# A change to a kernel

A Trainium2 kernel in raw Bass for eight cores. Each change is traced through the code before it is run; then its result is given, and at the end why.

## The inputs

The reference program's inputs, by name, type and shape, before any split over the cores:

~~~text
L0_attn_T: float32 [4, 4096, 1024]
L0_attn_norm_scale: float32 [1024]
L0_attn_in_w: float32 [2048, 1024]
L0_attn_in_b: float32 [2048]
L0_attn_dw_w: float32 [1024, 1, 3]
L0_attn_dw_b: float32 [1024]
L0_attn_pw_w: float32 [1024, 1024]
L0_attn_pw_b: float32 [1024]
L0_attn_f_win: float32 [64, 1024]
L0_attn_f_wout: float32 [1024, 64]
L0_attn_f_logA: float32 [64]
L0_attn_f_B: float32 [64]
L0_attn_f_C: float32 [64]
L0_attn_f_logdt: float32 []
L0_attn_b_win: float32 [64, 1024]
L0_attn_b_wout: float32 [1024, 64]
L0_attn_b_logA: float32 [64]
L0_attn_b_B: float32 [64]
L0_attn_b_C: float32 [64]
L0_attn_b_logdt: float32 []
L0_attn_out_w: float32 [1024, 1024]
L0_attn_out_b: float32 [1024]
L0_ffn_w1: float32 [1024, 4096]
L0_ffn_b1: float32 [4096]
L0_ffn_w2: float32 [4096, 1024]
L0_ffn_b2: float32 [1024]
~~~

## The kernel

This version passes the check below. Parts that the changes do not touch are left out, as marked.

~~~python
import itertools
import numpy as np
from contextlib import ExitStack
import concourse.bass as bass
import concourse.mybir as mybir
from concourse.bass_utils import run_bass_kernel_spmd
F32 = mybir.dt.float32
AF = mybir.ActivationFunctionType
ALU = mybir.AluOpType
NT, NOUT = 2114, 2048
D, DC, HC = 1024, 8, 32
GROUPS = [(0, 530), (530, 1058), (1058, 1586), (1586, 2114), (1536, 2048), (1024, 1536), (512, 1024), (0, 512)]
NQ, NP = 8, 4
GW, HW = 530, 265
CH = 4
LNS = [("ln1", 0), ("ln1", 1), ("ln2", 0), ("ln1", 2), ("ln2", 1), ("ln1", 3), ("ln2", 2), ("ln2", 3),
       ("ln3", 4), ("ln3", 5), ("ln3", 6), ("ln3", 7)]
Z_SLOTS = (6, 7, 8, 9, 10, 13, 14, 15)
WOUT_SLOTS = (9, 10, 13, 15)
ENDED = ((0, 1, 4, 5), (2, 3, 6, 7))
SB1, SB2, SINB, SINX, SPWB, SOUTB, SDW, SDWB, SNS = 0, 32, 40, 48, 56, 64, 72, 96, 104
SLOGA, SBP, SCP, SLOGDT = 112, 113, 114, 115
SPRM, SPBZ, SRC, SCON = 116, 136, 152, 168
NS = 172
COL_ABAR, COL_BBAR = SPRM + 3, SPRM + 15
O_XB = [0, DC * GW]
O_TN = 2 * DC * GW
O_LNX = O_TN + DC * (GW + 2)
O_LNT = O_LNX + DC * GW
O_H = O_LNT + 16 * HW
O_HT = O_H + DC * GW
O_W = O_HT + 16 * HW
WS = 7 * 512
O_SIDE = O_W + 4 * WS
O_DATA = O_SIDE + 2 * 1024
O_LN = O_DATA + NT + 2
O_GT = O_LN + 5 * GW
POOL_W = O_GT + 2 * GW
P_PW, P_INX, P_WOC = O_H, O_XB[1], O_GT
P_VT, P_WJ, P_WIN, P_WT = O_W + 2 * WS, O_W + 3 * WS, O_SIDE, O_SIDE + 1024
A11, A12, A21, A22, S1, S2, S4 = (512 * i for i in range(7))
S3 = A21
PRODUCTS = {1: (A11, ("b", 0, 0)), 6: (S2, ("t", 1)), 5: (S1, ("t", 0)), 7: (S3, ("t", 2)),
            2: (A12, ("b", 1, 0)), 4: (A22, ("t", 3)), 3: (S4, ("b", 1, 1))}
ORDER = (1, 6, 5, 2, 7, 3, 4)
BANK = {1: 0, 2: 0, 6: 2, 7: 2, 4: 2, 5: 4, 3: 4}
def half(q):
    return (GROUPS[q][1] - GROUPS[q][0]) // 2
def zhalf(g):
    return (min(GROUPS[g][1], NOUT) - GROUPS[g][0]) // 2
def ln2_in(q):
    return LNS.index(("ln2", q - 1)) if 0 < q < NP else None
def ln_next(q):
    return None if q in (NP - 1, NQ - 1) else LNS.index(("ln1" if q < NP else "ln3", q + 1))
def after_slot(q, t):
    i, j = ln2_in(q), ln_next(q)
    if i is not None and t == 1:
        yield ("mean", i)
    if i is not None and t == 2:
        yield ("msq", i)
    if 0 < q < NP and t == 5:
        yield ("v", q - 1)
# ... lines 63 to 68 left out
    if j is not None and t == 11:
        yield ("mean", j)
    if j is not None and t == 12:
        yield ("msq", j)
def between_passes():
    g, q = NP - 1, NP
    for m in range(DC):
        yield ("z", g - 1, m)
        if m == 2:
            yield ("mean", LNS.index(("ln2", g)))
        if m == 3:
            yield ("msq", LNS.index(("ln2", g)))
    yield ("v", g)
    for m in range(DC):
        yield ("z", g, m)
    for of in ((q, 0), (q, 1), (q, 2), (q + 1, 0), (q + 1, 1), (q + 1, 2), (q, 3), (q + 1, 3)):
        yield ("wout",) + of
    for m in range(DC):
        yield ("ow", q, m)
    for m in range(DC):
        yield ("ow", q + 1, m)
        if m == 1:
            yield ("mean", LNS.index(("ln3", q)))
        if m == 2:
            yield ("msq", LNS.index(("ln3", q)))
def build_nc():
    nc = bass.Bass("TRN2", target_bir_lowering=False)
    dram = lambda n, s, k: nc.dram_tensor(n, s, F32, kind=k).ap()
    ap_in = dram("T_fm", [D, NT], "ExternalInput")
    ap_smalls = dram("smalls", [128, NS], "ExternalInput")
    ap_w1 = dram("w1s", [CH, 4, 128, 2048], "ExternalInput")
    ap_w2 = dram("w2s", [CH, 4, 128, 2048], "ExternalInput")
    ap_wz = dram("wz_r", [DC, 128, 1024], "ExternalInput")
    ap_ow = dram("ow_r", [DC, 128, 1024], "ExternalInput")
    ap_inx = dram("in_wx", [D, D], "ExternalInput")
    ap_pw = dram("pw_w", [D, D], "ExternalInput")
    ap_win = dram("win_cat", [D, 128], "ExternalInput")
    ap_woc = dram("wout_cat", [128, D], "ExternalInput")
    ap_out = dram("out_fm", [D, NOUT], "ExternalOutput")
    ap_xsc = dram("x_sc", [D, NOUT], "Internal")
    ap_gsc = dram("gate_sc", [DC, 128, NOUT], "Internal")
    ap_vsc = dram("vt_sc", [3, 128, 1024], "Internal")
    ap_csc = dram("woc_sc", [128, 1024], "Internal")
    ap_wsc = dram("w_sc", [16, 2, 128, WS], "Internal")
    with ExitStack() as es:
        pool = es.enter_context(nc.sbuf_tensor("pool", [128, POOL_W], F32))
        SM = es.enter_context(nc.sbuf_tensor("smalls_s", [128, NS], F32))
        ONESD = es.enter_context(nc.sbuf_tensor("ones_d", [128, 128], F32))
        PS = es.enter_context(nc.psum_tensor("ps", [128, 8, 512], F32))
        sem = lambda n: es.enter_context(nc.semaphore(n))
        small_in, win_in, inx_in, ones = sem("small_in"), sem("win_in"), sem("inx_in"), sem("ones")
        pw_in = [sem("pw_in%d" % k) for k in range(DC)]
        x_in = [sem("x_in0"), sem("x_in1")]
        w_in, combined = [sem("w_in%d" % i) for i in range(4)], sem("combined")
        w_out = [sem("w_out%d" % i) for i in range(4)]
        side_in = [sem("side_in0"), sem("side_in1")]
        prm_a, prm_v = sem("prm_a"), sem("prm_v")
        fold_mm, fold_ev, vt_ev, con_ev = sem("fold_mm"), sem("fold_ev"), sem("vt_ev"), sem("con_ev")
        vt_out, woc_in, woc_ok, woc_out = sem("vt_out"), sem("woc_in"), sem("woc_ok"), sem("woc_out")
        up_mm, up_cp, up_ev, gelu, ht_ok = sem("up_mm"), sem("up_cp"), sem("up_ev"), sem("gelu"), sem("ht_ok")
        doubled, down_mm, down_ev = sem("doubled"), sem("down_mm"), sem("down_ev")
        vtap_mm, aux_mm = sem("vtap_mm"), sem("aux_mm")
        squared, sq_sum = sem("squared"), sem("sq_sum")
        mean_cp, var_ev, var_rec, root, v_ev = sem("mean_cp"), sem("var_ev"), sem("var_rec"), sem("root"), sem("v_ev")
        lnx_ok, lnt_ok, tn_ok, x2_ok = sem("lnx_ok"), sem("lnt_ok"), sem("tn_ok"), sem("x2_ok")
        gate_ok, gate_out = sem("gate_ok"), [sem("gate_out0"), sem("gate_out1")]
        gate_in, yg = [sem("gate_in%d" % i) for i in range(8)], sem("yg")
        scanned, x3_ok, x_out, halved, out_done = sem("scanned"), sem("x3_ok"), sem("x_out"), sem("halved"), sem("out_done")
        block = es.enter_context(nc.Block())
        def pv(off, w):
            return pool[:, off:off + w]
        def sc(col, n=1):
            return SM[:, col:col + n]
        def xk(q, k, n=None):
            return pv(O_XB[q % 2] + k * GW, 2 * half(q) if n is None else n)
        def tiles(off, first, n, h, w):
            a = pool[:, off + first * GW:off + (first + n) * GW].rearrange("p (k t) -> p k t", k=n)
            return a[:, :, h * w:(h + 1) * w]
        def combos(off, j, first, n, w):
            o = off + (4 * j + first) * HW
            return pool[:, o:o + n * HW].rearrange("p (k t) -> p k t", k=n)[:, :, :w]
        def moving(off_b, off_t, operand, k, n):
            if operand[0] == "b":
                return pv(off_b + (4 * operand[1] + k) * GW + operand[2] * n, n)
            return pv(off_t + (4 * operand[1] + k) * HW, n)
        def tn_place(g):
            return O_H if g == NP - 1 else O_TN
        def tn(g, k, a, w):
            return pv(tn_place(g) + k * (GW + 2) + 2 + a, w)
        def yg_place(q):
            return O_H + DC * (GW + 2) if q == NP + 1 else O_TN
        def gates_place(q, m):
            return {NP: O_LNX, NP + 1: O_LNT}[q] + 1024 * m if q < NP + 2 else O_GT
        def lnb(j, w):
            return pv(O_LN + j * GW, w)
        def pair(b, n):
            return PS[:, b:b + 2, :n]
        def two(ap):
            return ap.rearrange("p (h n) -> p h n", h=2)
        def gt(s, w):
            return pv(O_GT + (s % 2) * GW, w)
        order = [("mean", 0), ("msq", 0)]
        aux_bank, aux_before = {("mean", 0): 6, ("msq", 0): 4}, {("mean", 0): None, ("msq", 0): None}
        held = {6: ("mean", 0)}
        for q in range(NQ):
            for t in range(16):
# ... lines 175 to 193 left out
        def side_user_done(e, block):
            kind, q, m = block
            if kind == "vt":
                e.wait_ge(vtap_mm, 3 * q + m + 1)
            elif kind == "woc":
                e.wait_ge(aux_mm, aux_count["wout", NP + 1 if q == NP else q, 3])
            else:
                e.wait_ge(aux_mm, aux_count[block])
        def read_out(e, what):
            kind, *of = what
            if kind == "main":
                e.wait_ge(down_ev, 9 * (8 * NP - 1) + {0: 6, 2: 9, 4: 8}[of[0]])
            elif kind == "mean":
                e.wait_ge(mean_cp, of[0] + 1)
            elif kind == "msq":
                e.wait_ge(var_ev, of[0] + 1)
            elif kind == "v":
# ... lines 211 to 217 left out
        def aux_done(e, *what):
            e.wait_ge(aux_mm, aux_count[what])
        @block.sync
        def _(e):
            side_of = {b: n for n, b in enumerate(side_blocks)}
            def load(q, src):
                a, b = GROUPS[q]
                to = pv(O_XB[q % 2], DC * GW).rearrange("p (k t) -> p k t", k=DC)[:, :, :b - a]
                e.dma_start(out=to, in_=src[:, a:b].rearrange("(k p) t -> p k t", p=128)).then_inc(x_in[q % 2], 16)
            def load_pair(q, t):
                c, s = t // 4, 16 * q + t
                src = ap_w1 if t % 4 < 2 else ap_w2
                if s >= 2:
                    u, v = divmod(s - 2, 4)
                    if v < 2:
                        e.wait_ge(up_mm, 7 * (2 * u + v + 1))
                    else:
                        e.wait_ge(down_mm, 7 * (2 * u + v - 1))
                for p in range(2):
                    n = 2 * (s % 2) + p
                    if q == 0:
                        if s >= 2:
                            e.wait_ge(w_out[n], 16 * (s // 2))
                        e.dma_start(out=pv(O_W + n * WS, 2048), in_=src[c, 2 * (t % 2) + p]).then_inc(w_in[n], 16)
                    else:
                        if s < 18:
                            e.wait_ge(w_out[n], 16 * 8)
                        e.dma_start(out=pv(O_W + n * WS, WS), in_=ap_wsc[t, p]).then_inc(w_in[n], 16)
            def load_side(kind, q, m):
                n = side_of[kind, q, m]
                if n >= 2:
                    side_user_done(e, side_blocks[n - 2])
                src = ap_csc if kind == "woc" else {"vt": ap_vsc, "z": ap_wz, "ow": ap_ow}[kind][m]
                e.dma_start(out=pv(O_SIDE + (n % 2) * 1024, 1024), in_=src).then_inc(side_in[n % 2], 16)
            def store_x2(g):
                a, w = GROUPS[g][0], 2 * zhalf(g)
                for k in range(DC):
                    e.wait_ge(x2_ok, DC * g + k + 1)
                    e.dma_start(out=ap_xsc[k * 128:(k + 1) * 128, a:a + w], in_=xk(g, k, w)).then_inc(x_out, 16)
            def store_out(q):
                a, b = GROUPS[q]
                for n, m in enumerate(ENDED[0] + ENDED[1]):
                    e.wait_ge(halved, DC * (q - NP) + n + 1)
                    e.dma_start(out=ap_out[m * 128:(m + 1) * 128, a:b], in_=xk(q, m)).then_inc(out_done, 16)
            e.dma_start(out=sc(0, NS), in_=ap_smalls).then_inc(small_in, 16)
            e.dma_start(out=pv(P_WIN, 1024).rearrange("p (k n) -> p k n", k=DC),
                        in_=ap_win.rearrange("(k p) n -> p k n", p=128)).then_inc(win_in, 16)
            for k in range(DC):
                e.dma_start(out=pv(P_PW + k * 1024, 1024), in_=ap_pw[k * 128:(k + 1) * 128, :]).then_inc(pw_in[k], 16)
            load(0, ap_in)
            for k in range(DC):
                e.dma_start(out=pv(P_INX + k * 1024, 1024), in_=ap_inx[k * 128:(k + 1) * 128, :]).then_inc(inx_in, 16)
            load_pair(0, 0)
            e.wait_ge(woc_ok, 1)
            e.dma_start(out=ap_csc, in_=pv(P_WOC, 1024)).then_inc(woc_out, 16)
            e.wait_ge(vt_ev, DC)
            for j in range(3):
                e.dma_start(out=ap_vsc[j].rearrange("p (k n) -> p k n", k=DC),
                            in_=pv(P_VT, 3072).rearrange("p (k j n) -> p k j n", k=DC, j=3)[:, :, j, :]).then_inc(vt_out, 16)
            e.wait_ge(vt_out, 48)
            e.wait_ge(woc_out, 16)
            e.wait_ge(con_ev, 1)
            load_pair(0, 1)
            load(1, ap_in)
            for q in range(NQ):
                for t in range(16):
                    if q % NP or t >= 2:
                        load_pair(q, t)
                    if t == 2 and q > NP:
                        store_out(q - 1)
                        if q + 1 < NQ:
                            e.wait_ge(out_done, 16 * DC * (q - NP))
                            load(q + 1, ap_xsc)
                    if t == 6 and 0 < q < NP:
                        load_side("vt", q - 1, 2)
                    if t == 8 and 0 < q < NP:
                        store_x2(q - 1)
                        if q + 1 < NP:
                            e.wait_ge(x_out, 16 * DC * q)
                            load(q + 1, ap_in)
                    for what in after_slot(q, t):
# ... lines 299 to 343 left out
        def _(e):
            next_side = itertools.count()
            def side():
                n = next(next_side)
                e.wait_ge(side_in[n % 2], 16 * (n // 2 + 1))
                return O_SIDE + (n % 2) * 1024
            def stat(what, i):
                n, b = half(LNS[i][1]), aux_bank[what, i]
                e.wait_ge(sq_sum, DC * (i + 1))
                src = lnb(0 if what == "mean" else 1, 2 * n)
                e.matmul(PS[:, b, :n], ONESD[:, :], src[:, :n], start=True, stop=True)
                e.matmul(PS[:, b + 1, :n], ONESD[:, :], src[:, n:], start=True, stop=True).then_inc(aux_mm, 1)
            def v_tile(g):
                b, n = aux_bank["v", g], half(g)
                e.wait_ge(tn_ok, DC * (g + 1))
                for j in range(3):
                    w = side()
                    for h in range(2):
                        for k in range(DC):
                            mm = e.matmul(PS[:, b + h, :n], pv(w + k * 128, 128), tn(g, k, h * n - 2 + j, n),
                                          start=j + k == 0, stop=j == 2 and k == DC - 1)
                    mm.then_inc(vtap_mm, 1)
            def z_tile(g, m):
                w, b, n = side(), aux_bank["z", g, m], zhalf(g)
                e.wait_ge(tn_ok, DC * (g + 1))
                for h in range(2):
                    for k in range(DC):
                        mm = e.matmul(PS[:, b + h, :n], pv(w + k * 128, 128), tn(g, k, h * n, n),
                                      start=k == 0, stop=k == DC - 1)
                mm.then_inc(aux_mm, 1)
            woc = {}
            def wout_tile(q, m):
                b, n, of = aux_bank["wout", q, m], 2 * half(q), max(q, NP + 1)
                if of not in woc:
                    woc[of] = side()
                e.wait_ge(scanned, 2)
                for h in range(2):
                    mm = e.matmul(PS[:, b + h, :n], pv(woc[of] + (2 * m + h) * 128, 128),
                                  pv(O_DATA + 1 + GROUPS[q][0], n), start=True, stop=True)
                mm.then_inc(aux_mm, 1)
            def ow_tile(q, m):
                w, b, n = side(), aux_bank["ow", q, m], 2 * half(q)
                e.wait_ge(yg, max(yg_count[q, j] for j in range(4)))
                for k in range(DC):
                    mm = e.matmul(PS[:, b, :n], pv(w + k * 128, 128), pv(yg_place(q) + k * 512, n),
                                  start=k == 0, stop=k == DC - 1)
                mm.then_inc(aux_mm, 1)
            def aux(what):
                if aux_before[what]:
                    read_out(e, aux_before[what])
                kind, *of = what
                if kind in ("mean", "msq"):
                    stat(kind, *of)
                else:
                    {"v": v_tile, "z": z_tile, "wout": wout_tile, "ow": ow_tile}[kind](*of)
            def product(p, s, n, off_b, off_t, done):
                which, operand = PRODUCTS[p]
                for i in range(2):
                    for k in range(4):
                        mm = e.matmul(PS[:, BANK[p] + i, :n], pv(O_W + (2 * (s % 2) + i) * WS + which + k * 128, 128),
                                      moving(off_b, off_t, operand, k, n), start=p in (1, 6, 5) and k == 0,
                                      stop=k == 3, skip_group_check=True)
                mm.then_inc(done, 1)
            def banks_free(p, q, t):
                up, r = t % 4 < 2, t % 4
                u = 8 * q + 2 * (t // 4) + r % 2
                if p in (7, 2, 4, 3):
                    if up and p == 2:
                        e.wait_ge(up_cp, u + 1)
                    elif up:
                        e.wait_ge(up_ev, 5 * u + {7: 1, 3: 2, 4: 3}[p])
                    else:
                        e.wait_ge(down_ev, 9 * u + {2: 3, 7: 4, 3: 5, 4: 7}[p])
                elif q == 0 and t == 0:
                    e.wait_ge(*{1: (vt_ev, 6), 6: (vt_ev, 8), 5: (con_ev, 1)}[p])
                elif q == NP and t == 0:
                    read_out(e, main_after[BANK[p]])
                elif r in (1, 2):
                    v = u - 1 if r == 1 else u + 1
                    if p == 1:
                        e.wait_ge(gelu, 8 * v + 2)
                    else:
                        e.wait_ge(up_ev, 5 * v + {6: 5, 5: 4}[p])
                else:
                    e.wait_ge(down_ev, 9 * (u - 1) + {1: 6, 6: 9, 5: 8}[p])
            e.wait_ge(ones, 1)
            e.wait_ge(win_in, 16)
            for k in range(DC):
                e.wait_ge(pw_in[k], 16)
                for d in range(DC):
                    mm = e.matmul(PS[:, d, :128], pv(P_PW + k * 1024 + d * 128, 128), pv(P_WIN + k * 128, 128),
                                  start=k == 0, stop=k == DC - 1, skip_group_check=True)
            mm.then_inc(fold_mm, 1)
            e.wait_ge(fold_ev, DC)
            aux(("mean", 0))
            aux(("msq", 0))
            e.wait_ge(inx_in, 16 * DC)
            for d in range(DC):
                if d >= 4:
                    e.wait_ge(vt_ev, d - 3)
                for k in range(DC):
                    mm = e.matmul(PS[:, d % 4, :384], pv(P_INX + k * 1024 + d * 128, 128), pv(P_WJ + k * 384, 384),
                                  start=k == 0, stop=k == DC - 1)
                mm.then_inc(fold_mm, 1)
            e.wait_ge(var_ev, 1)
            e.wait_ge(prm_v, 3)
            for k in range(DC):
                e.matmul(PS[:, 5, :2], pv(P_WT + k * 128, 128), sc(SRC + 2 * k, 2), start=k == 0, stop=False)
            for k in range(DC):
                mm = e.matmul(PS[:, 5, :2], pv(P_WIN + k * 128, 128), sc(SPBZ + 2 * k, 2), start=False, stop=k == DC - 1)
            mm.then_inc(fold_mm, 1)
            for q in range(NQ):
                n = half(q)
                for t in range(16):
                    s, r, up = 16 * q + t, t % 4, t % 4 < 2
                    u = 8 * q + 2 * (t // 4)
                    off_b, off_t, done = (O_LNX, O_LNT, up_mm) if up else (O_H, O_HT, down_mm)
                    e.wait_ge(w_in[2 * (s % 2)], 16 * (s // 2 + 1))
                    e.wait_ge(w_in[2 * (s % 2) + 1], 16 * (s // 2 + 1))
                    for p in ORDER:
                        if r == 2:
                            if p in (1, 2, 3):
                                e.wait_ge(gelu, 8 * u + 8 + {1: 2, 3: 4, 2: 8}[p])
                            else:
                                e.wait_ge(ht_ok, 4 * u + 4 + {5: 1, 6: 2, 7: 3, 4: 4}[p])
                        elif t == 0 and p == 1:
                            e.wait_ge(lnx_ok, DC * (q + 1))
                        elif t == 0 and p == 6:
                            e.wait_ge(lnt_ok, 8 * (q + 1))
                        if p == 6:
                            e.wait_ge(combined, min(2 * s, 30) + 2)
                        banks_free(p, q, t)
                        product(p, s, n, off_b, off_t, done)
                    for what in after_slot(q, t):
                        aux(what)
                if q == NP - 1:
                    for what in between_passes():
                        aux(what)
        @block.scalar
        def _(e):
            def act(out, in_, func, **kw):
                e.drain()
                return e.activation(out=out, in_=in_, func=func, **kw)
            def squares(i, ks):
                name, q = LNS[i]
                for k in ks:
                    n = DC * i + k
                    if k == 0:
                        if i and LNS[i - 1][0] == "ln2":
                            e.wait_ge(x2_ok, DC * (LNS[i - 1][1] + 1))
                        elif i:
                            e.wait_ge(var_ev, i)
                        if name == "ln1":
                            e.wait_ge(x_in[q % 2], 16 * (q // 2 + 1))
                        elif name == "ln2":
                            e.wait_ge(down_ev, 72 * (q + 1))
                    if k >= 2:
                        e.wait_ge(sq_sum, n - 1)
                    if name == "ln3":
                        e.wait_ge(x3_ok, DC * (q - NP) + k + 1)
                    act(lnb(2 + k % 2, 2 * half(q)), xk(q, k), AF.Square,
                        scale=0.5 if name == "ln2" else 1.0).then_inc(squared, 1)
            def mean_out(i):
                n, s = half(LNS[i][1]), 0.5 if LNS[i][0] == "ln2" else 1.0
                aux_done(e, "mean", i)
                b = aux_bank["mean", i]
                act(two(lnb(4, 2 * n)), pair(b, n), AF.Copy, scale=s)
                act(two(lnb(2, 2 * n)), pair(b, n), AF.Square, scale=s).then_inc(mean_cp, 1)
            roots_before = [sum(2 if n == "ln2" else 1 for n, _ in LNS[:i]) for i in range(len(LNS))]
            def root1(i):
                w = 2 * half(LNS[i][1])
                e.wait_ge(var_rec, roots_before[i] + 1)
                act(lnb(1, w), lnb(1, w), AF.Sqrt).then_inc(root, 1)
            def root2(i):
                w = 2 * half(LNS[i][1])
                e.wait_ge(var_rec, roots_before[i] + 2)
                act(lnb(2, w), lnb(0, w), AF.Sqrt).then_inc(root, 1)
            def gate(g, m):
                n, s = zhalf(g), DC * g + m
                aux_done(e, "z", g, m)
                if s >= 2:
                    e.wait_ge(gate_out[s % 2], 16 * (s // 2))
                else:
                    e.wait_ge(woc_out, 16)
                act(two(gt(s, 2 * n)), pair(aux_bank["z", g, m], n), AF.Sigmoid, bias=sc(SINB + m)).then_inc(gate_ok, 1)
                e.wait_ge(gate_ok, s + 1)
                a = GROUPS[g][0]
                e.dma_start(out=ap_gsc[m, :, a:a + 2 * n], in_=gt(s, 2 * n)).then_inc(gate_out[s % 2], 16)
            def gates_stored(s):
                e.wait_ge(gate_out[0], 16 * (s // 2))
                e.wait_ge(gate_out[1], 16 * (s // 2))
            def load_gates(q, m):
                a, b = GROUPS[q]
                if q >= NP + 2 and yg_count[q, m] > 9:
                    e.wait_ge(yg, yg_count[q, m] - 1)
                e.dma_start(out=pv(gates_place(q, m), 1024).rearrange("p (m t) -> p m t", m=2),
                            in_=ap_gsc[2 * m:2 * m + 2, :, a:b].rearrange("m p t -> p m t")).then_inc(gate_in[4 * (q % 2) + m], 16)
            def halve(q, r):
                e.wait_ge(down_ev, 9 * (8 * q + 7 + r))
                for m in ENDED[r]:
                    act(xk(q, m), xk(q, m), AF.Copy, scale=0.5).then_inc(halved, 1)
            P = SPRM
            e.dma_start(out=pv(P_WOC, 1024), in_=ap_woc).then_inc(woc_in, 16)
            e.wait_ge(small_in, 16)
            act(sc(P + 0), sc(SLOGDT), AF.Exp)
            act(sc(P + 1), sc(SLOGA), AF.Exp).then_inc(prm_a, 1)
            e.wait_ge(prm_v, 1)
            act(sc(P + 3), sc(P + 2), AF.Exp, scale=-1.0).then_inc(prm_a, 1)
            squares(0, range(DC))
            mean_out(0)
            for d in range(DC):
                e.wait_ge(fold_mm, d + 2)
                act(pv(P_VT + d * 384, 384), PS[:, d % 4, :384], AF.Copy).then_inc(vt_ev, 1)
                if d == 0:
                    root1(0)
            for q in range(NQ):
                n = half(q)
                i, j = ln2_in(q), ln_next(q)
                for t in range(16):
                    c, r = t // 4, t % 4
                    for what in (after_slot(q, t - 1) if t else after_slot(q - 1, 15) if q else ()):
                        if what[0] == "z":
                            gate(*what[1:])
                        elif what[0] == "mean":
                            mean_out(what[1])
                    if t == 0 and q > NP:
                        halve(q - 1, 1)
                    if t == 0 and i is not None:
                        squares(i, (0, 1))
                    if r < 2:
                        u = 8 * q + 2 * c + r
                        f = 2 * r
                        e.wait_ge(up_mm, 7 * u + 1)
                        act(tiles(O_H, 4 + f, 2, 0, n), pair(0, n), AF.Copy).then_inc(up_cp, 1)
                        if t == 0 and i is not None:
                            squares(i, (2, 3, 4, 5, 6))
                        if t == 13 and j is not None:
                            root1(j)
                        e.wait_ge(up_mm, 7 * u + 4)
                        for p in range(2):
                            act(pv(O_H + (f + p) * GW, n), PS[:, p, :n], AF.Gelu, bias=sc(SB1 + 8 * c + f + p)).then_inc(gelu, 1)
                        for m, h, ready in ((4, 1, 3), (0, 1, 4), (4, 0, 5)):
                            e.wait_ge(up_ev, 5 * u + ready)
                            for p in range(2):
                                of = pv(O_H + (m + f + p) * GW + h * n, n)
                                act(of, of, AF.Gelu, bias=sc(SB1 + 8 * c + m + f + p)).then_inc(gelu, 1)
                    if t == 0:
                        if i is not None:
                            squares(i, (7,))
                        e.wait_ge(lnx_ok, DC * (q + 1))
                        for k in range(DC):
                            act(xk(q, k), xk(q, k), AF.Identity, scale=2.0, bias=sc(SB2 + k)).then_inc(doubled, 1)
                    if t == 3 and i is not None:
                        root1(i)
# ... lines 598 to 604 left out
                if q == NP - 1:
                    i = LNS.index(("ln2", q))
                    squares(i, range(DC))
                    for m in range(3):
                        gate(q - 1, m)
                    mean_out(i)
                    gate(q - 1, 3)
                    root1(i)
# ... lines 613 to 626 left out
                    squares(i, range(DC))
                    mean_out(i)
                    root1(i)
            halve(NQ - 1, 1)
        @block.vector
        def _(e):
            def tt(out, a, b, op):
                e.drain()
                return e.tensor_tensor(out=out, in0=a, in1=b, op=op)
            def ts(out, a, s1, s2, op0, op1):
                e.drain()
                return e.tensor_scalar(out=out, in0=a, scalar1=s1, scalar2=s2, op0=op0, op1=op1)
            def stt(out, a, s, b, op0, op1):
                e.drain()
                return e.scalar_tensor_tensor(out=out, in0=a, scalar=s, in1=b, op0=op0, op1=op1)
            def recip(out, a):
                e.drain()
                return e.reciprocal(out=out, in_=a)
            def sums(i, ks):
                name, q = LNS[i]
                w = 2 * half(q)
                if name == "ln1" and ks[0] == 0:
                    e.wait_ge(x_in[q % 2], 16 * (q // 2 + 1))
                for k in ks:
                    if k == 1:
                        tt(lnb(0, w), xk(q, 0), xk(q, 1), ALU.add)
                    elif k > 1:
                        tt(lnb(0, w), lnb(0, w), xk(q, k), ALU.add)
                    e.wait_ge(squared, DC * i + k + 1)
                    s = lnb(2 + k % 2, w)
                    if k == 0:
                        ts(lnb(1, w), s, 1.0, 0.0, ALU.mult, ALU.add).then_inc(sq_sum, 1)
                    else:
                        tt(lnb(1, w), lnb(1, w), s, ALU.add).then_inc(sq_sum, 1)
            roots_before = [sum(2 if n == "ln2" else 1 for n, _ in LNS[:i]) for i in range(len(LNS))]
            def variance(i):
                n = half(LNS[i][1])
                w = 2 * n
                aux_done(e, "msq", i)
                e.wait_ge(mean_cp, i + 1)
                tt(two(lnb(0, w)), pair(aux_bank["msq", i], n), two(lnb(2, w)), ALU.subtract).then_inc(var_ev, 1)
                if LNS[i][0] != "ln2":
                    ts(lnb(0, w), lnb(0, w), 1e-5, 0.0, ALU.add, ALU.add)
                    recip(lnb(1, w), lnb(0, w)).then_inc(var_rec, 1)
                else:
                    ts(lnb(3, w), lnb(0, w), 1e-5, 0.0, ALU.add, ALU.add)
                    recip(lnb(1, w), lnb(3, w))
                    tt(lnb(2, w), lnb(0, w), lnb(1, w), ALU.mult).then_inc(var_rec, 1)
            def second_factor(i):
                w = 2 * half(LNS[i][1])
                ts(lnb(3, w), lnb(2, w), 1e-6, 0.0, ALU.add, ALU.add)
                recip(lnb(0, w), lnb(3, w)).then_inc(var_rec, 1)
            def normalize(i, ks):
                q = LNS[i][1]
                w = 2 * half(q)
                if ks[0] == 0:
                    e.wait_ge(root, roots_before[i] + 1)
                    if q:
                        e.wait_ge(up_mm, 56 * q)
                for k in ks:
                    to = pv(O_LNX + k * GW, w)
                    tt(to, xk(q, k), lnb(4, w), ALU.subtract)
                    tt(to, to, lnb(1, w), ALU.mult).then_inc(lnx_ok, 1)
            def combine3(off_b, off_t, f, n, done):
                b = lambda k, h: tiles(off_b, 4 * k + f, 2, h, n)
                t = lambda j: combos(off_t, j, f, 2, n)
                tt(t(0), b(0, 1), b(0, 0), ALU.subtract).then_inc(done, 1)
                tt(t(1), b(1, 1), t(0), ALU.subtract).then_inc(done, 1)
                tt(t(2), b(1, 1), b(0, 1), ALU.subtract).then_inc(done, 1)
            def combine1(off_b, off_t, f, n, done):
                tt(combos(off_t, 3, f, 2, n), tiles(off_b, 4 + f, 2, 0, n), combos(off_t, 1, f, 2, n),
                   ALU.subtract).then_inc(done, 1)
            def combine(off_b, off_t, f, n, done):
                combine3(off_b, off_t, f, n, done)
                combine1(off_b, off_t, f, n, done)
            def normalize2(i, ks):
                g = LNS[i][1]
                w = 2 * half(g)
                if ks[0] == 0:
                    e.wait_ge(root, roots_before[i] + 2)
                    tt(lnb(3, w), lnb(1, w), lnb(2, w), ALU.mult)
                    new = pv(tn_place(g), DC * (GW + 2)).rearrange("p (k t) -> p k t", k=DC)
                    if g == 0:
# ... lines 710 to 718 left out
                for k in ks:
                    t = lnb(0 if k % 2 else 2, w)
                    stt(t, xk(g, k), 0.5, lnb(4, w), ALU.mult, ALU.subtract)
                    stt(tn(g, k, 0, w), t, sc(SNS + k), lnb(3, w), ALU.mult, ALU.mult).then_inc(tn_ok, 1)
            def residual2(i, ks):
                g = LNS[i][1]
                w = 2 * half(g)
                if ks[0] == 0:
                    ts(lnb(0, w), lnb(1, w), 0.5, 0.5, ALU.mult, ALU.add)
                    tt(lnb(2, w), lnb(4, w), lnb(1, w), ALU.mult)
                for k in ks:
                    tt(xk(g, k), xk(g, k), lnb(0, w), ALU.mult)
                    tt(xk(g, k), xk(g, k), lnb(2, w), ALU.subtract).then_inc(x2_ok, 1)
            def v_out(g):
                a, n = GROUPS[g][0], half(g)
                e.wait_ge(vtap_mm, 3 * g + 3)
                to = pv(O_DATA + a, 2 * n)
                ts(two(to), pair(aux_bank["v", g], n), sc(SCON), sc(COL_BBAR), ALU.add, ALU.mult).then_inc(v_ev, 1)
                if g == 0:
                    tt(pv(O_DATA + 1, 1), pv(O_DATA + 1, 1), sc(SCON + 3), ALU.subtract)
                lo, hi = O_DATA + max(a, 1), O_DATA + min(a + 2 * n, NOUT + 1)
                e.drain()
                scan = e.tensor_tensor_scan(out=pool[0:64, lo:hi], data0=SM[0:64, COL_ABAR:COL_ABAR + 1].broadcast_to([64, hi - lo]),
                                     data1=pool[0:64, lo:hi], initial=0.0 if g == 0 else pool[0:64, lo - 1:lo],
                                     op0=ALU.mult, op1=ALU.add)
                if g == NP - 1:
                    scan.then_inc(scanned, 1)
            def scan_back():
                lo, hi = O_DATA + 1, O_DATA + NT
                e.drain()
                e.tensor_tensor_scan(out=pool[64:128, hi - 1:lo - 1:-1],
                                     data0=SM[64:128, COL_ABAR:COL_ABAR + 1].broadcast_to([64, hi - lo]),
                                     data1=pool[64:128, hi - 1:lo - 1:-1], initial=0.0,
                                     op0=ALU.mult, op1=ALU.add).then_inc(scanned, 1)
            def gated(q, m):
                aux_done(e, "wout", q, m)
                e.wait_ge(gate_in[4 * (q % 2) + m], 16 * (q // 2 - 1))
                tt(two(pv(yg_place(q) + m * 1024, 1024)), pair(aux_bank["wout", q, m], 512),
                   two(pv(gates_place(q, m), 1024)), ALU.mult).then_inc(yg, 1)
            def attended(q, m):
                if m == 0:
                    e.wait_ge(x_in[q % 2], 16 * (q // 2 + 1))
                aux_done(e, "ow", q, m)
                stt(xk(q, m), PS[:, aux_bank["ow", q, m], :2 * half(q)], sc(SOUTB + m), xk(q, m),
                    ALU.add, ALU.add).then_inc(x3_ok, 1)
            def between_a(q, t, i, j):
# ... lines 765 to 821 left out
                    if t == 6:
                        residual2(i, (3, 4))
                if j is not None:
                    if t == 10:
                        sums(j, (5, 6, 7))
                    if t == 12:
                        variance(j)
                    if t == 13:
                        normalize(j, (0,))
                    if t == 14:
                        normalize(j, (2, 6))
            P = SPRM
            e.wait_ge(small_in, 16)
            e.wait_ge(prm_a, 1)
            tt(sc(P + 2), sc(P + 1), sc(P + 0), ALU.mult).then_inc(prm_v, 1)
            e.wait_ge(prm_a, 2)
            ts(sc(P + 5), sc(P + 1), 1e-6, 0.0, ALU.is_lt, ALU.add)
            ts(sc(P + 6), sc(P + 1), -1.0, 0.0, ALU.mult, ALU.add)
            ts(sc(P + 7), sc(P + 5), -1.0, 1.0, ALU.mult, ALU.add)
            ts(sc(P + 4), sc(P + 3), 1.0, -1.0, ALU.mult, ALU.add)
            tt(sc(P + 8), sc(P + 6), sc(P + 7), ALU.mult)
            tt(sc(P + 9), sc(P + 8), sc(P + 5), ALU.add)
            recip(sc(P + 10), sc(P + 9))
            tt(sc(P + 11), sc(P + 4), sc(P + 10), ALU.mult)
            tt(sc(P + 12), sc(P + 5), sc(P + 0), ALU.mult)
            tt(sc(P + 13), sc(P + 11), sc(P + 7), ALU.mult)
            tt(sc(P + 14), sc(P + 13), sc(P + 12), ALU.add)
            tt(sc(P + 15), sc(P + 14), sc(SBP), ALU.mult).then_inc(prm_v, 1)
            for k in range(DC):
                tt(sc(SRC + 2 * k + 1), sc(SDW + 3 * k), sc(SINX + k), ALU.mult)
                stt(sc(SRC + 2 * k), sc(SDW + 3 * k + 1), sc(SINX + k), sc(SRC + 2 * k + 1), ALU.mult, ALU.add)
                stt(sc(SRC + 2 * k), sc(SDW + 3 * k + 2), sc(SINX + k), sc(SRC + 2 * k), ALU.mult, ALU.add)
                last = tt(sc(SRC + 2 * k), sc(SRC + 2 * k), sc(SDWB + k), ALU.add)
            last.then_inc(prm_v, 1)
            e.wait_ge(fold_mm, 1)
            for d in range(DC):
                src = PS[:, d, :128]
                for j in range(3):
                    ts(pv(P_WJ + d * 384 + j * 128, 128), src, sc(SDW + 3 * d + j), 0.0, ALU.mult, ALU.add)
                ts(pv(P_WT + d * 128, 128), src, 1.0, 0.0, ALU.mult, ALU.add).then_inc(fold_ev, 1)
            sums(0, range(DC))
            e.wait_ge(woc_in, 16)
            ts(pv(P_WOC, 1024), pv(P_WOC, 1024), sc(SCP), 0.0, ALU.mult, ALU.add).then_inc(woc_ok, 1)
            variance(0)
            normalize(0, range(DC))
            combine(O_LNX, O_LNT, 0, half(0), lnt_ok)
            combine(O_LNX, O_LNT, 2, half(0), lnt_ok)
            e.wait_ge(fold_mm, 10)
            ts(sc(SCON, 2), PS[:, 5, :2], 1.0, 0.0, ALU.mult, ALU.add).then_inc(con_ev, 1)
            tt(sc(SCON + 3), sc(SCON + 1), sc(COL_BBAR), ALU.mult)
            for q in range(NQ):
                n = half(q)
                i, j = ln2_in(q), ln_next(q)
                for t in range(16):
                    c, r = t // 4, t % 4
                    u, f = 8 * q + 2 * c + r % 2, 2 * (r % 2)
                    if r < 2:
                        h12, h21, h22 = tiles(O_H, f, 2, 1, n), tiles(O_H, 4 + f, 2, 0, n), tiles(O_H, 4 + f, 2, 1, n)
                        e.wait_ge(up_cp, u + 1)
                        e.wait_ge(up_mm, 7 * u + 2)
                        tt(h12, pair(2, n), h21, ALU.add).then_inc(up_ev, 1)
                        e.wait_ge(up_mm, 7 * u + 3)
                        tt(h22, pair(4, n), h21, ALU.add).then_inc(up_ev, 1)
                        if r == 1:
                            e.wait_ge(gelu, 8 * u)
                            combine(O_H, O_HT, 0, n, ht_ok)
                        between_a(q, t, i, j)
                        e.wait_ge(up_mm, 7 * u + 5)
                        tt(h22, pair(2, n), h22, ALU.add).then_inc(up_ev, 1)
                        if r == 0:
                            between_m(q, t, i, j)
                        e.wait_ge(up_mm, 7 * u + 6)
                        tt(h12, pair(4, n), h12, ALU.add).then_inc(up_ev, 1)
                        if r == 1:
# ... lines 896 to 957 left out
def _smalls(g, swap):
    sm = np.zeros((128, NS), np.float32)
    cols = lambda k, n: g(k).reshape(n, 128).T
    sm[:, SB1:SB1 + 32] = cols("L0_ffn_b1", 32)
    sm[:, SB2:SB2 + 8] = cols("L0_ffn_b2", 8)
    in_b = g("L0_attn_in_b")
    sm[:, SINX:SINX + 8] = in_b[:1024].reshape(8, 128).T
    sm[:, SINB:SINB + 8] = in_b[1024:].reshape(8, 128).T
    sm[:, SPBZ:SPBZ + 16:2] = cols("L0_attn_pw_b", 8)
    sm[:, SOUTB:SOUTB + 8] = cols("L0_attn_out_b", 8)
    dw = g("L0_attn_dw_w").reshape(D, 3)[:, ::-1 if swap else 1]
    for k in range(DC):
        sm[:, SDW + k * 3:SDW + k * 3 + 3] = dw[k * 128:(k + 1) * 128, :]
    sm[:, SDWB:SDWB + 8] = cols("L0_attn_dw_b", 8)
    sm[:, SNS:SNS + 8] = cols("L0_attn_norm_scale", 8)
    both = ("b", "f") if swap else ("f", "b")
    for col, what in ((SLOGA, "logA"), (SBP, "B"), (SCP, "C")):
        sm[:, col] = np.concatenate([g("L0_attn_%s_%s" % (x, what)) for x in both])
    sm[:, SLOGDT] = np.concatenate([np.full(64, g("L0_attn_%s_logdt" % x).reshape(-1)[0]) for x in both])
    return sm
def kernel(**inputs):
    g = lambda k: np.ascontiguousarray(np.asarray(inputs[k], np.float32))
    cc = np.ascontiguousarray
    in_w = g("L0_attn_in_w")
    rows = lambda w: cc(w.T.reshape(8, 128, 8, 128).transpose(2, 1, 0, 3).reshape(8, 128, 1024))
    shared = dict(
        w1s=cc(g("L0_ffn_w1").reshape(8, 128, 4, 2, 4, 128).transpose(2, 4, 1, 3, 0, 5).reshape(4, 4, 128, 2048)),
        w2s=cc(g("L0_ffn_w2").reshape(4, 8, 128, 2, 4, 128).transpose(0, 4, 2, 3, 1, 5).reshape(4, 4, 128, 2048)),
        wz_r=rows(in_w[1024:]),
        ow_r=rows(g("L0_attn_out_w")),
        in_wx=cc(in_w[:1024]),
        pw_w=g("L0_attn_pw_w"),
    )
    sides = []
    for both in (("f", "b"), ("b", "f")):
        sides.append(dict(
            win_cat=cc(np.concatenate([g("L0_attn_%s_win" % x) for x in both], 0).T),
            wout_cat=cc(np.concatenate([g("L0_attn_%s_wout" % x).T for x in both], 0)),
            smalls=_smalls(g, both[0] == "b"),
        ))
    T = g("L0_attn_T")
    nc = build_nc()
    in_maps = []
    for c in range(8):
        seq = T[c // 2] if c % 2 == 0 else T[c // 2][::-1]
        in_maps.append(dict(shared, T_fm=cc(seq[:NT].T), **sides[c % 2]))
    res = run_bass_kernel_spmd(nc, in_maps, core_ids=list(range(8)))
    out = np.empty((4, 4096, 1024), np.float32)
    for c in range(8):
        own = res.results[c]["out_fm"].T
        if c % 2 == 0:
            out[c // 2, :NOUT] = own
        else:
            out[c // 2, NOUT:] = own[::-1]
    return out
~~~

## The check

Each version is built for the chip and then run in the instruction-level simulator with its race detector on. The run must end, and the outputs must be finite and agree with the reference within bounds. A version can fail by a data race, a semaphore race, a deadlock, NaN or inf, wrong values, a read of memory that it has not written, or a refusal by the build. The simulator fills memory that was never written with NaN and refuses most reads of bytes that still belong to an earlier tile.

## Change 1, to the kernel above

~~~diff
--- before.py
+++ after.py
@@ -102,7 +102,7 @@
     ap_ow = dram("ow_r", [DC, 128, 1024], "ExternalInput")
     ap_inx = dram("in_wx", [D, D], "ExternalInput")
     ap_pw = dram("pw_w", [D, D], "ExternalInput")
-    ap_win = dram("win_cat", [D, 128], "ExternalInput")
+    ap_win = dram("win_r", [128, D], "ExternalInput")
     ap_woc = dram("wout_cat", [128, D], "ExternalInput")
     ap_out = dram("out_fm", [D, NOUT], "ExternalOutput")
     ap_xsc = dram("x_sc", [D, NOUT], "Internal")
@@ -123,7 +123,7 @@
         w_out = [sem("w_out%d" % i) for i in range(4)]
         side_in = [sem("side_in0"), sem("side_in1")]
         prm_a, prm_v = sem("prm_a"), sem("prm_v")
-        fold_mm, fold_ev, vt_ev, con_ev = sem("fold_mm"), sem("fold_ev"), sem("vt_ev"), sem("con_ev")
+        fold_mm, fold_ev, wt_ev, vt_ev, con_ev = sem("fold_mm"), sem("fold_ev"), sem("wt_ev"), sem("vt_ev"), sem("con_ev")
         vt_out, woc_in, woc_ok, woc_out = sem("vt_out"), sem("woc_in"), sem("woc_ok"), sem("woc_out")
         up_mm, up_cp, up_ev, gelu, ht_ok = sem("up_mm"), sem("up_cp"), sem("up_ev"), sem("gelu"), sem("ht_ok")
         doubled, down_mm, down_ev = sem("doubled"), sem("down_mm"), sem("down_ev")
@@ -259,9 +259,7 @@
                 for n, m in enumerate(ENDED[0] + ENDED[1]):
                     e.wait_ge(halved, DC * (q - NP) + n + 1)
                     e.dma_start(out=ap_out[m * 128:(m + 1) * 128, a:b], in_=xk(q, m)).then_inc(out_done, 16)
-            e.dma_start(out=sc(0, NS), in_=ap_smalls).then_inc(small_in, 16)
-            e.dma_start(out=pv(P_WIN, 1024).rearrange("p (k n) -> p k n", k=DC),
-                        in_=ap_win.rearrange("(k p) n -> p k n", p=128)).then_inc(win_in, 16)
+            e.dma_start(out=pv(P_WIN, 1024), in_=ap_win).then_inc(win_in, 16)
             for k in range(DC):
                 e.dma_start(out=pv(P_PW + k * 1024, 1024), in_=ap_pw[k * 128:(k + 1) * 128, :]).then_inc(pw_in[k], 16)
             load(0, ap_in)
@@ -435,10 +433,11 @@
                                   start=k == 0, stop=k == DC - 1, skip_group_check=True)
             mm.then_inc(fold_mm, 1)
             e.wait_ge(fold_ev, DC)
-            aux(("mean", 0))
-            aux(("msq", 0))
             e.wait_ge(inx_in, 16 * DC)
             for d in range(DC):
+                if d == 2:
+                    aux(("mean", 0))
+                    aux(("msq", 0))
                 if d >= 4:
                     e.wait_ge(vt_ev, d - 3)
                 for k in range(DC):
@@ -543,18 +542,23 @@
                 for m in ENDED[r]:
                     act(xk(q, m), xk(q, m), AF.Copy, scale=0.5).then_inc(halved, 1)
             P = SPRM
+            e.dma_start(out=sc(0, NS), in_=ap_smalls).then_inc(small_in, 16)
             e.dma_start(out=pv(P_WOC, 1024), in_=ap_woc).then_inc(woc_in, 16)
             e.wait_ge(small_in, 16)
             act(sc(P + 0), sc(SLOGDT), AF.Exp)
             act(sc(P + 1), sc(SLOGA), AF.Exp).then_inc(prm_a, 1)
             e.wait_ge(prm_v, 1)
             act(sc(P + 3), sc(P + 2), AF.Exp, scale=-1.0).then_inc(prm_a, 1)
+            e.wait_ge(fold_mm, 1)
+            for d in range(DC):
+                act(pv(P_WT + d * 128, 128), PS[:, d, :128], AF.Copy).then_inc(wt_ev, 1)
             squares(0, range(DC))
-            mean_out(0)
             for d in range(DC):
                 e.wait_ge(fold_mm, d + 2)
                 act(pv(P_VT + d * 384, 384), PS[:, d % 4, :384], AF.Copy).then_inc(vt_ev, 1)
-                if d == 0:
+                if d == 1:
+                    mean_out(0)
+                if d == 2:
                     root1(0)
             for q in range(NQ):
                 n = half(q)
@@ -853,12 +857,12 @@
                 stt(sc(SRC + 2 * k), sc(SDW + 3 * k + 2), sc(SINX + k), sc(SRC + 2 * k), ALU.mult, ALU.add)
                 last = tt(sc(SRC + 2 * k), sc(SRC + 2 * k), sc(SDWB + k), ALU.add)
             last.then_inc(prm_v, 1)
-            e.wait_ge(fold_mm, 1)
             for d in range(DC):
-                src = PS[:, d, :128]
+                src = pv(P_WT + d * 128, 128)
+                e.wait_ge(wt_ev, d + 1)
                 for j in range(3):
-                    ts(pv(P_WJ + d * 384 + j * 128, 128), src, sc(SDW + 3 * d + j), 0.0, ALU.mult, ALU.add)
-                ts(pv(P_WT + d * 128, 128), src, 1.0, 0.0, ALU.mult, ALU.add).then_inc(fold_ev, 1)
+                    last = ts(pv(P_WJ + d * 384 + j * 128, 128), src, sc(SDW + 3 * d + j), 0.0, ALU.mult, ALU.add)
+                last.then_inc(fold_ev, 1)
             sums(0, range(DC))
             e.wait_ge(woc_in, 16)
             ts(pv(P_WOC, 1024), pv(P_WOC, 1024), sc(SCP), 0.0, ALU.mult, ALU.add).then_inc(woc_ok, 1)
@@ -991,7 +995,7 @@
     sides = []
     for both in (("f", "b"), ("b", "f")):
         sides.append(dict(
-            win_cat=cc(np.concatenate([g("L0_attn_%s_win" % x) for x in both], 0).T),
+            win_r=cc(np.concatenate([g("L0_attn_%s_win" % x) for x in both], 0).reshape(128, 8, 128).transpose(2, 1, 0).reshape(128, 1024)),
             wout_cat=cc(np.concatenate([g("L0_attn_%s_wout" % x).T for x in both], 0)),
             smalls=_smalls(g, both[0] == "b"),
         ))
~~~

### Trace

1. The diff, hunk by hunk:
 - The DRAM input `win_cat` [1024,128] becomes `win_r` [128,1024].
 - A new semaphore `wt_ev` is made.
 - On sync, the smalls load goes and the P_WIN load becomes one plain copy, still on `win_in`.
 - On PE, the stats `("mean",0)` (banks 6,7) and `("msq",0)` (banks 4,5) move from before the second fold loop to its trip d=2.
 - On scalar, the smalls load is added. Eight copies from PS banks 0..7 to P_WT are added, counted by `wt_ev`. `mean_out(0)` moves to d=1 and `root1(0)` to d=2.
 - On vector, `wait_ge(fold_mm, 1)` goes. The products read P_WT in place of PSUM, and `fold_ev` sits on the third `ts`.
 - On the host, `win_r` is built by reshape and transpose.

2. Does `win_r` hold the same bytes in SBUF? Let W be the concatenation, [128 n, 1024]. Before, column k*128+n of partition p held win_cat[k*128+p, n] = W[n, k*128+p]. Now `reshape(128, 8, 128)` gives [n,k,p], and `transpose(2, 1, 0)` gives [p,k,n], flattened to [p, k*128+n]. For p=3, k=2, n=5 both give W[5,259]. The tensor name and the key in `sides` are both `win_r`, and both shapes are [128,1024] since D=1024. The layout agrees.

3. Who needs the smalls, now issued on the scalar queue? Scalar has `e.wait_ge(small_in, 16)` before `act(sc(P + 0), ...)`, and vector has the same wait before its first `tt`. PE reads SPBZ and SRC only after `e.wait_ge(prm_v, 3)`, which vector raises after its own small_in wait. One DMA increments `small_in`, so 16 means that everything has landed, as the Trainium skill's DMA page states for the full count. The wait on scalar comes after the issue on scalar, so nothing blocks it. P_WOC on the same queue has its own `woc_in`.

4. The P_WT path. PE's first loop writes banks d=0..7, columns 0..127, with `mm.then_inc(fold_mm, 1)` on the last matmul. The Trainium skill's tensor-engine page says matmuls complete in program order, so fold_mm=1 covers all eight banks. Scalar waits `fold_mm, 1`, then copies bank d to P_WT+128d, raising wt_ev 1..8. Vector at d waits `wt_ev, d + 1`: 1 at d=0, 4 at d=3, 8 at d=7. Only scalar increments wt_ev, in order. Each range is written before it is read.

5. Can PE overwrite a bank scalar still reads? PE passes `e.wait_ge(fold_ev, DC)` only once vector has finished d=7, which required wt_ev 8. All eight scalar reads of PSUM are therefore complete before bank 0 is rewritten by the second loop or banks 4..7 by the stats. `fold_ev` is on the third `ts` alone; `ts` calls `e.drain()` first, so the two earlier writes of P_WJ are finished. Vector no longer touches these banks here.

6. P_WT's later readers and reuse. PE's bias matmuls read `pv(P_WT + k * 128, 128)` well after fold_ev 8, which carries scalar's writes along. P_WT is O_SIDE+1024, a side slot. On sync every printed side load stands after `e.wait_ge(con_ev, 1)`; con_ev follows `fold_mm, 10`, the end of those bias matmuls, and vector's own reads. The slot is reused only after its last read.

7. Is there a cycle in the new order? First part:
 - Scalar waits prm_v 1, which vector raises from prm_a 1; then fold_mm 1, which needs only loads and `ones`.
 - Vector waits wt_ev and raises fold_ev to 8.
 - Then scalar `squares(0)` and vector `sums(0)` interlock: squares k=2 waits sq_sum 1, k=7 waits sq_sum 6; sums k waits squared k+1. Vector reaches sums without waiting on anything after scalar's wt copies.
 No loop so far.

8. Second part, the fold trips.
 - PE d=0 gives fold_mm 2, d=1 gives 3, with no vt_ev wait.
 - At d=2 `stat` waits sq_sum 8, supplied in step 7, and raises aux_mm 1 then 2. Then d=2 and d=3 give 4 and 5.
 - Scalar d=0 waits 2, d=1 waits 3; then `mean_out(0)` waits aux_mm 1, which PE raises without any vt_ev.
 - Scalar d=2 waits 4, then `root1(0)` waits var_rec 1. Vector's `variance(0)` needs aux_mm 2 and mean_cp 1, both given earlier, after woc_in from a load already issued.
 - PE d=4 waits vt_ev 1, d=5 waits 2, d=6 waits 3, d=7 waits 4. Scalar d=3 follows root1 and gives 4; d=7 gives 8.
 Every wait has a supplier that does not sit behind it.

9. Banks during the mixed section. The folds use d%4, banks 0..3; stats use 6,7 and 4,5, n=265 of 512. Scalar's `mean_out` reads 6,7 and vector's variance reads 4,5 while PE writes 0..3: disjoint banks. Rewriting bank 0 at d=4 waits vt_ev 1, the copy of d=0. The bias matmuls in bank 5 still wait `var_ev, 1`. Slot 0 of the main loop waits vt_ev 6 and 8 for banks 0..3 and con_ev for bank 4. These counts are unchanged, because vt_ev still runs 1..8.

10. LN scratch. `mean_out(0)` writes lnb(4) and lnb(2). lnb(2) was last read by vector at k=6, and aux_mm 1 implies sq_sum 8, so that read is over. PE reads lnb(0) and lnb(1) in the stats; vector rewrites them only after aux_mm 2. `root1` writes lnb(1) after var_rec, and `normalize` waits root 1. vt copies write P_VT (O_W+2*WS, 3072 of 3584 columns), away from O_LN and from P_WJ one slot higher.

11. Does a question of legality or accumulation arise? Scalar may read PSUM and write SBUF; vector `ts` from SBUF takes [P,1] scalars. Starting the stats between d=1 and d=2 leaves no fold group open, since d=1 stopped at k=7 and the banks differ. aux_mm order (mean, then msq) matches the start of `order`.

12. The gpsimd block and parts of after_slot, between_a, read_out and others are left out; no printed name that they could use has changed its count, and the verdict does not rest on them. The riskiest access is the rewriting of PS banks that scalar now reads; `e.wait_ge(fold_ev, DC)` closes it through `e.wait_ge(wt_ev, d + 1)`. The forecast is that the version should pass.

Verdict before the run: it passes the check (chance of passing: 94 in 100).

### Result

The version passed the check. It also gave the right result on a Trainium2 chip.

## Why change 1 passed

A near version failed with a data race:

~~~text
PsumBankConflict: PSUM bank conflict (core 0): DVE READ(ps) and the earlier Activation READ(ps) both use PSUM bank 0, partitions 0-31, and nothing orders them: the earlier instruction is Activation instruction #6 and engine DVE is only synchronized with Activation instructions through #5.
Prior Instruction I-11275 : ACT Activation out=[dt.float32@pool_set+45056:[[51906, 128], [1, 128]]] in=[dt.float32@ps_set:[[4096, 128], [1, 128]], 0, 1, 0] func=ActivationFunctionType.Copy  update:S[wt_ev]++1
[cut]
~~~

From that version to this one:

~~~diff
--- before.py
+++ after.py
@@ -434,5 +434,4 @@
             mm.then_inc(fold_mm, 1)
             e.wait_ge(fold_ev, DC)
-            e.wait_ge(wt_ev, DC)
             e.wait_ge(inx_in, 16 * DC)
             for d in range(DC):
@@ -859,7 +858,7 @@
                 last = tt(sc(SRC + 2 * k), sc(SRC + 2 * k), sc(SDWB + k), ALU.add)
             last.then_inc(prm_v, 1)
-            e.wait_ge(fold_mm, 1)
             for d in range(DC):
-                src = PS[:, d, :128]
+                src = pv(P_WT + d * 128, 128)
+                e.wait_ge(wt_ev, d + 1)
                 for j in range(3):
                     last = ts(pv(P_WJ + d * 384 + j * 128, 128), src, sc(SDW + 3 * d + j), 0.0, ALU.mult, ALU.add)
~~~

The weakest place is the eight PSUM banks that the fold leaves for two engines. Scalar now copies `PS[:, d, :128]` into P_WT. In the near version vector also read `src = PS[:, d, :128]` after the same `e.wait_ge(fold_mm, 1)`, so both engines were released together onto bank 0.

The message reports that: a DVE read of bank 0 unordered against an Activation Copy that carries `update:S[wt_ev]++1`. The part printed does not show the DVE instruction; likely it is the first `ts` of d=0.

The rule comes from the message and from the Trainium skill's PSUM page: two engines may not use one bank and quadrant at once, reads against reads included.

In this version vector takes `src = pv(P_WT + d * 128, 128)` after `e.wait_ge(wt_ev, d + 1)`. It has left those banks, and each P_WT range is complete before it is read.

The same wait makes PE's `e.wait_ge(wt_ev, DC)` needless. `fold_ev` reaches 8 only after vector has passed wt_ev 8, so `e.wait_ge(fold_ev, DC)` already puts all eight scalar reads before PE rewrites banks 0 to 7. In the kernel before the change only vector read these banks here.

The trace in hindsight. The forecast was right. Steps 4 and 5 decided it: vector waits on wt_ev, no longer reads the banks, and fold_ev 8 implies wt_ev 8. Step 12 names PE's rewriting as the riskiest access, while the near run failed on two readers; step 5 covers that pair with "Vector no longer touches these banks here". Recounted: fold_mm ends at 1 + 8 + 1 = 10, and the vt_ev waits at d=4 to 7 are 1 to 4. The passing run settles the deadlock doubt of steps 7 and 8 in the simulator, and the run on the chip gave the right result. Step 12 sets aside the left-out gpsimd block and the other hidden lines without resting on them.

To carry over. When a PSUM evacuation moves to another engine, check that the old reader no longer reads the same banks unordered beside it, and that the wait before the banks are rewritten still implies the new reader's completion.
